# A change to a kernel

A Trainium2 kernel in Tile. Each change is traced through the code before it is run; then its result is given, and at the end why.

## The inputs

The reference program's inputs, by name, type and shape:

~~~text
x: float32 [2708, 512]
adj: float32 [2708, 2708]
L0_gnn_W: float32 [4, 128, 128]
L0_gnn_V: float32 [4, 2, 128, 1]
L0_gnn_enc_bn_gamma: float32 [512]
L0_gnn_enc_bn_beta: float32 [512]
L0_gnn_enc_mlp_W: float32 [512, 512]
L0_gnn_enc_mlp_b: float32 [512]
L0_gnn_enc_mlp_bn_gamma: float32 [512]
L0_gnn_enc_mlp_bn_beta: float32 [512]
L0_gnn_dec_mlp_W: float32 [512, 512]
L0_gnn_dec_mlp_b: float32 [512]
L0_gnn_dec_mlp_bn_gamma: float32 [512]
L0_gnn_dec_mlp_bn_beta: float32 [512]
L1_gnn_W: float32 [512, 512]
L1_gnn_b: float32 [512]
L2_gnn_weight: float32 [512, 512]
L2_gnn_bias: float32 [512]
L2_gnn_node_w: float32 [512, 1]
L2_gnn_edge_w: float32 [512, 512]
L3_gnn_Wq: float32 [512, 512]
L3_gnn_bq: float32 [512]
L3_gnn_Wk: float32 [512, 512]
L3_gnn_bk: float32 [512]
L3_gnn_Wv: float32 [512, 512]
L3_gnn_bv: float32 [512]
~~~

## The kernel

This version passes the check below. Parts that the changes do not touch are left out, as marked.

~~~python
from contextlib import ExitStack, nullcontext
import concourse.bass as bass
import concourse.tile as tile
from concourse import bass_isa, mybir
from concourse._compat import with_exitstack
from concourse.masks import make_identity
F32 = mybir.dt.float32
F32R = mybir.dt.float32r
BF16 = mybir.dt.bfloat16
U8 = mybir.dt.uint8
AF = mybir.ActivationFunctionType
ALU = mybir.AluOpType
AX = mybir.AxisListType
PSUM = bass.MemoryType.PSUM
P = 128
# ... lines 16 to 47 left out
):
    nc = tc.nc
    N, F = x.shape
    H = w0.shape[1]
    C = F // P
    NT = (N + P - 1) // P
    NFULL = N // P
    BLOCKS = [(i * P, min(P, N - i * P)) for i in range(NT)]
    BANK = 512
    Q = 32
    REST = N - NFULL * P
# ... lines 59 to 61 left out
    small = ctx.enter_context(tc.tile_pool(name="small", bufs=4))
# ... lines 63 to 95 left out
        st = small.tile([P, 6], F32, tag="ln_st", name="ln_st")
# ... lines 97 to 108 left out
    NHALF, HB, HP = 2, 3, 2
# ... lines 110 to 117 left out
    DR = P + 1
    PER = BANK // DR
# ... lines 120 to 123 left out
    TURNS = (NB + QUAD - 1) // QUAD
# ... lines 125 to 131 left out
    dram = ctx.enter_context(tc.tile_pool(name="dram", bufs=1, space=bass.MemoryType.DRAM))
# ... lines 133 to 139 left out
    pf = feats.enter_context(tc.tile_pool(name="feat", bufs=1, side="right"))
    with ExitStack() as l0:
        p0 = l0.enter_context(tc.tile_pool(name="l0", bufs=1))
# ... lines 143 to 168 left out
        def project(att, psum):
# ... lines 170 to 248 left out
            def rest(step):
                with tc.issue_after(step.ins):
                    for jt in range(AT_ONCE, NT):
                        values_of(jt)
                    for ci in range(HB, NCH):
                        c0, w = CHUNKS[ci]
                        f1c = att.tile([P, BW], F32, tag="rs", name="f1c")
                        f1_rows(ci, f1c)
                        nc.gpsimd.dma_start(f1_d[:, c0 : c0 + w], f1c[0 : 32 * H : 32, :w])
                    copies(xw[:, NT - 1].rearrange("p h e -> p (h e)"))
                    copies(f2h[:, NT - 1, :])
                    nc.vector.tensor_scalar(bm1, prm_sb[:, MB_DEC, :], 1.0, None, ALU.subtract)
# ... lines 261 to 271 left out
        def attention_pass(values, first, att, psum, finish, f1b=None, blocks=(), spread=None, rest=None):
# ... lines 273 to 288 left out
            def form(hf, p, jt, att, prepare, f1b, tv):
                h0, w = HSPAN[hf]
                j0, n = BLOCKS[jt]
                src = adjT if prepare else adj_d
# ... lines 293 to 321 left out
                for k in range(HP):
                    h = HP * p + k
                    with tc.issue_after(turn.ins) if turn else nullcontext():
                        tanh = nc.scalar.activation(
# ... lines 326 to 328 left out
                            bias=f2h[:n, jt, h : h + 1],
                            scale=0.5,
                        )
                ab = a[:n, :w].unsqueeze(1).to_broadcast([n, HP, w])
                step = nc.vector.scalar_tensor_tensor(tv, tv, GUARD, ab, ALU.add, ALU.mult)
                exp = nc.scalar.activation(tv, tv, AF.Exp, scale=0.5)
# ... lines 335 to 378 left out
                    psum.tile([P, HP, BANK], F32, tag=f"po{q}", name="po", bufs=1)
# ... lines 380 to 384 left out
                    psum.tile([P, BANK], F32, tag=f"psm{k}", name="po", bufs=1)
# ... lines 386 to 388 left out
            later = []
            loads = []
            opening = {}
            po = None
            turns, waiting, held = [], [], []
            parts = [(hf, p) for hf in range(NHALF) for p in range(H // HP)]
            steps = [(part, place) for part in parts for place in range(NT)]
            front = 2 if first else 0
            last_step, rb = None, None
            for k in range(len(steps) + front):
                if k < len(steps):
# ... lines 400 to 431 left out
                    kept = kept_d.get((hf, p, jt))
                    if kept is None or first:
                        rows = n if n == P else HR
                        last_step = form(hf, p, jt, att, prepare, f1b, t[:rows, :, :w])
                        if rest is not None:
                            rest(last_step)
                            rest = None
# ... lines 439 to 450 left out
                if po is None:
                    po = banks()
# ... lines 453 to 460 left out
                waiting.append(lambda a=(1, part, place, t): node_sums(*a))
# ... lines 462 to 475 left out
        def elu(pool, ps, w, bias=None, less=-1.0, dst=None, last=False):
# ... lines 477 to 486 left out
            dst = r if dst is None else dst
# ... lines 488 to 491 left out
        def batch_scale(stats, gamma, name, more=0):
# ... lines 493 to 496 left out
            scale = pf.tile([P, C], F32, name=f"{name}_scale")
            inv_std(scale, mv[:, :, 1], BN_EPS)
            nc.vector.tensor_tensor(scale, scale, prm_sb[:, gamma, :], ALU.mult)
            return scale, mv[:, :, 0]
        ready = [None]
        def batch_shift(scale, mean, beta, name):
            shift = pf.tile([P, C], F32, name=f"{name}_shift")
            nc.vector.tensor_tensor(shift, mean, scale, ALU.mult)
            ready[0] = nc.vector.tensor_tensor(shift, prm_sb[:, beta, :], shift, ALU.subtract)
            return shift
        def small_product(ps, w, v, row):
            for c in range(C):
                nc.tensor.matmul(
                    ps[:1, :F], v[:, c : c + 1], w[:, c, :], start=(c == 0), stop=(c == C - 1)
                )
            nc.vector.tensor_copy(row, ps[:1, :F])
# ... lines 513 to 522 left out
        bias = p0.tile([P, 2, C], F32, name="enc_bias")
        with (
            tc.tile_pool(name="att_a", bufs=2) as att,
            tc.tile_pool(name="ps_a", bufs=1, space=PSUM) as psum,
        ):
            f1b, blocks, spread, rest = project(att, psum)
            mlp_w = []
            ft = feat_tile("ft")
            def keep(hf, p, po, later):
                h0, w = HSPAN[hf]
                if hf == 0 and p == 0:
                    mlp_w.append(load_mlp(enc_wT, "enc_w"))
                kept = []
                all_rows = wide_tile(att, "rows").rearrange("p (k r d) -> p k r d", k=HP, d=P)
                for k in range(HP):
# ... lines 538 to 545 left out
                    for b, g in groups:
                        m = NODES[hf][g[0]][1]
                        src = po[k][b][:m, g[0] % PER * DR : (g[-1] % PER + 1) * DR]
                        src = src.rearrange("p (r e) -> p r e", e=DR)
                        own = rc[:m, g[0] : g[-1] + 1]
                        nc.vector.tensor_scalar(own, src[:, :, P], TINY, None, ALU.max)
                        nc.vector.reciprocal(own, own)
                        nc.vector.tensor_tensor(
                            rows[:m, g[0] : g[-1] + 1, :],
                            src[:, :, :P],
                            own.unsqueeze(2).to_broadcast([m, len(g), P]),
                            ALU.mult,
                        )
                    kept.append((rows, rc))
                def turn(k):
                    h = HP * p + k
                    rows, rc = kept[k]
                    for b in range(TURNS):
                        slots = range(b * QUAD, min(NB, (b + 1) * QUAD))
                        bank = po[1][(TURNS * k + b) % (HB + 1)]
# ... lines 566 to 586 left out
                        dst = ft[:, h, h0 + c0 : h0 + c0 + cw]
                        nc.vector.tensor_copy(dst, bank[:, :cw])
                        later.append(
                            lambda dst=dst, n=TURNS * hf + b: nc.vector.bn_stats(
                                stats[:, h, n, :], dst
# ... lines 592 to 594 left out
            attention_pass(xw, True, att, psum, keep, f1b, blocks, spread, rest)
# ... lines 596 to 602 left out
            for name, w in (("wq", wq), ("wk", wk)):
                for part in range(2):
                    tag = "z" if len(raws) == 3 else "a"
                    t = att.tile([P, HW], F32, tag=tag, name=name, bufs=1 if tag == "z" else 4)
                    t = t[:, : half * F].rearrange("p (c o) -> p c o", c=half)
# ... lines 608 to 613 left out
                    raws.append(t)
            for k, wt in enumerate((wqT, wkT)):
# ... lines 616 to 626 left out
        with (
            tc.tile_pool(name="att_c", bufs=1) as att,
            tc.tile_pool(name="ps_c", bufs=1, space=PSUM) as psum,
        ):
            mqk = emb[:, NT - 3 * C : NT - 2 * C, :]
            def merged(c):
                ps = psum.tile([P, F], F32, tag="misc", name="ps_m", bufs=2)
# ... lines 634 to 641 left out
                nc.scalar.activation(mqk[:, c, :], ps, AF.Copy, scale=qscale)
# ... lines 643 to 645 left out
            pm = small_product(
                psum.tile([P, F], F32, tag="misc", name="ps_shift", bufs=2),
# ... lines 648 to 651 left out
            nc.vector.tensor_tensor(bias[:, 0, :], pm, prm_sb[:, MB_ENC, :], ALU.add)
            nc.vector.tensor_scalar(bias[:, 1, :], bias[:, 0, :], 1.0, None, ALU.subtract)
            for c in range(C):
                if c % 2:
                    nc.scalar.activation(
                        enc_w[:, c, :], enc_w[:, c, :], AF.Copy, scale=scale1[:, c : c + 1]
                    )
                else:
                    nc.vector.tensor_scalar(
                        enc_w[:, c, :], enc_w[:, c, :], scale1[:, c : c + 1], None, ALU.mult
# ... lines 662 to 671 left out
            pu = small_product(
                psum.tile([P, F], F32, tag="misc", name="ps_u", bufs=2),
# ... lines 674 to 677 left out
            nc.scalar.activation(uq, pu, AF.Copy, scale=qscale)
            turned = 0
            for ci, (c0, w) in enumerate(CHUNKS):
                pss = []
                for o in range(C):
                    if o % HP == 0:
                        slot = (C * ci + o) // HP % HB
                        pair = psum.tile([P, HP, BANK], F32, tag=f"po{slot}", name="ps_mlp")
# ... lines 686 to 694 left out
                    pss.append(ps)
                for o in range(C):
                    dst = ft[:, o, c0 : c0 + w]
                    r = elu(
                        att, pss[o][:, :w], w, bias[:, 0, o : o + 1], bias[:, 1, o : o + 1]
                    )
                    nc.vector.scalar_tensor_tensor(
                        dst, dst, scale1[:, o : o + 1], r, ALU.mult, ALU.add
                    )
                    nc.vector.bn_stats(stats[:, o, ci, :], dst)
                while turned < NT and sum(BLOCKS[turned]) <= c0 + w:
                    j0, n = BLOCKS[turned]
# ... lines 707 to 709 left out
                    nc.scalar.copy(emb[:n, turned, :], tp[:n].rearrange("p c d -> p (c d)"))
                    turned += 1
# ... lines 712 to 720 left out
            def centre(pm):
# ... lines 722 to 734 left out
                for c in range(C):
                    nc.vector.scalar_tensor_tensor(
                        w1_held[:, c, :], pm, -1.0 / F, w1_held[:, c, :], ALU.mult, ALU.add
# ... lines 738 to 740 left out
            early = [ci for ci, (c0, w) in enumerate(PIECES) if C * (c0 + w) <= (NT - C) * F]
# ... lines 742 to 746 left out
            def decode(hf, p, po, rb):
# ... lines 748 to 756 left out
                last = p + 1 == H // HP
                final = last and hf == NHALF - 1
                def take(k, q):
                    h = HP * p + k
                    q0, qw = HCH[hf][q]
                    nc.vector.scalar_tensor_tensor(
                        t[:, h, q0 : q0 + qw],
                        po[HB * k + q][:, :qw],
                        scale2[:, h : h + 1],
                        rb[:, k, q0 : q0 + qw],
                        ALU.mult,
                        ALU.mult,
                    )
                def shifted(k, q):
# ... lines 771 to 773 left out
                    nc.vector.scalar_tensor_tensor(
                        y, y, shift2[:, h : h + 1], linked[:, q0 : q0 + qw], ALU.add, ALU.mult
                    )
                def turn(k, q):
# ... lines 778 to 780 left out
                    ps = po[HB * k + q]
# ... lines 782 to 784 left out
                    elu(att, ps[:, :qw], qw, dst=y)
                def mlp(q, o, st, wide, part=None):
                    q0, qw = HCH[hf][q]
                    nth = HB * hf + q
                    if part is not None:
                        q0, qw, nth = q0 + part * (qw // 2), qw // 2, nth + part
                    done = part in (None, 1)
# ... lines 792 to 806 left out
                    r = elu(
# ... lines 808 to 812 left out
                        dst=r,
                        last=final and q + 1 == HB and o + 1 == C and done,
                    )
                    st.setdefault("sums", []).append((t[:, o, q0 : q0 + qw], r, o, nth))
                    def add(dst, y, r, o, nth):
                        nc.vector.tensor_tensor(dst, y, r, ALU.add)
                        nc.vector.bn_stats(stats[:, o, nth, :], dst)
                    if not done:
                        y, r, o, nth = st["sums"].pop()
# ... lines 822 to 834 left out
                if not final:
# ... lines 836 to 838 left out
                    rest = [lambda k=k, q=q: after(k, q) for k in range(HP) for q in range(HB)]
                    for q in range(HB if last else 0):
                        st = {}
                        wide = q + 1 == HB
                        dest = spare if wide else rest
# ... lines 844 to 846 left out
                    return rest
# ... lines 848 to 862 left out
                for q in range(HB):
# ... lines 864 to 871 left out
                    if q == 0:
                        centre(po[0])
# ... lines 874 to 878 left out
                rest = [
# ... lines 880 to 884 left out
                wk_again = rest[0][:, : C * F].rearrange("p (c o) -> p c o", c=C)
                wq_again = rest[1][:, : C * P].rearrange("p (c o) -> p c o", c=C)
                mqk = rest[1][:, C * P : C * P + F]
                w1_sb = pf.tile([P, C, F], F32, tag="mlp_w", name="w1_sb")
                with tc.issue_after(last_dec[0].ins):
# ... lines 890 to 893 left out
                with tc.issue_after(last_dec[0].ins):
                    for o in range(C):
                        nc.tensor.matmul(
                            po[1],
# ... lines 898 to 902 left out
                nc.scalar.activation(mqk, po[1], AF.Copy, scale=qscale)
# ... lines 904 to 910 left out
        nc.vector.tensor_scalar(dsum, dsum, -1.0, float(N), ALU.mult, ALU.add)
# ... lines 912 to 915 left out
    with (
        tc.tile_pool(name="l1", bufs=1) as p1,
        tc.tile_pool(name="l1ps", bufs=2, space=PSUM) as psum,
        ExitStack() as main,
    ):
        hid_hi = p1.tile([P, NT, F], F32R, name="hid_hi")
        hid_lo = p1.tile([P, NT, F], F32R, name="hid_lo")
        nc.gpsimd.memset(hid_hi[:, NT - 1, :].bitcast(F32), 0.0)
        work = main.enter_context(tc.tile_pool(name="l1w", bufs=2))
        with tc.tile_pool(name="l1a", bufs=1) as pre:
# ... lines 926 to 928 left out
            turned = 0
            for ci, (c0, w) in enumerate(PIECES):
                for c in range(C):
                    cols = ot[:, c, c0 : c0 + w]
                    nc.scalar.activation(
                        cols,
                        cols,
                        AF.Identity,
                        bias=shift3[:, c : c + 1],
                        scale=scale3[:, c : c + 1],
                    )
                    nc.vector.tensor_tensor(cols, cols, x_held[ci][:, c, :], ALU.add)
                while turned < NT and sum(BLOCKS[turned]) <= c0 + w:
                    it = turned
                    i0, n = BLOCKS[it]
# ... lines 944 to 946 left out
                    ps = psum.tile([P, F], F32, tag="po1", name="ps_hid")
# ... lines 948 to 951 left out
                    nc.vector.tensor_scalar(less[:n], mean, rstd, -1.0, ALU.mult, ALU.mult)
                    nc.scalar.activation(xs[:n, it, :], rows, AF.Identity, bias=less[:n], scale=rstd)
                    full = pre.tile([P, F], F32, tag="full", name="full")
                    nc.vector.scalar_tensor_tensor(
                        full[:n], ps[:n], rstd, b1_sb[:n], ALU.mult, ALU.add
                    )
                    nc.scalar.copy(hid_hi[:n, it, :], full[:n])
                    nc.vector.tensor_tensor(
# ... lines 960 to 962 left out
                        ALU.subtract,
                    )
                    turned += 1
            nc.gpsimd.dma_start(hid_hi[Q : Q + REST, NT - 1, :], hid_lo[:REST, NT - 1, :])
        feats.close()
        l2_weights = ExitStack()
        pw2 = l2_weights.enter_context(tc.tile_pool(name="l2wt", bufs=1, side="right"))
        G = 4
        later = []
        for g in range(0, NT, G):
# ... lines 973 to 980 left out
            pos = {
                it: psum.tile([P, F], F32, tag=f"po{it - g}", name="ps_nb", bufs=1 + (it - g < 2))
                for it in group
            }
            for jt, (j0, m) in enumerate(BLOCKS):
                if later and jt % 4 == 3:
                    y, n = later.pop(0)
                    layer_norm(y, y, n)
                raw = work.tile([P, G * P], F32, tag="raw", name="raw", bufs=5)
                a = work.tile([P, G * P], F32R, tag="at", name="at", bufs=3)
# ... lines 991 to 994 left out
                with tc.issue_after(ready[0].ins) if g == 0 and jt < 5 else nullcontext():
# ... lines 996 to 999 left out
                for it in group:
                    n = BLOCKS[it][1]
                    at = a[:, (it - g) * P : (it - g) * P + n]
                    for k, half in enumerate(halves):
# ... lines 1004 to 1010 left out
            for it in group:
                n = BLOCKS[it][1]
                y = xs[:n, it, :]
                nc.vector.scalar_tensor_tensor(
                    y, pos[it][:n], rdeg[:n, it : it + 1], y, ALU.mult, ALU.add
                )
                later.append((y, n))
        last_rows = later
    featp = ctx.enter_context(tc.tile_pool(name="featp", bufs=1))
    GROUP = 2
    HF = F // 2
    assert NT % GROUP == 0 and NFULL == NT - 1 and HF == 2 * P
    GROUPS = [[g, g + 1] for g in range(0, NT, GROUP)]
    NG = len(GROUPS)
    REMNANT = NG - 1
    GSPAN = [(g[0] * P, sum(BLOCKS[it][1] for it in g)) for g in GROUPS]
    GW = GROUP * P
    x2_d = dram.tile([N, F], F32, name="x2_d")
    x3_d = dram.tile([N, F], F32, name="x3_d")
    v3_d = dram.tile([N, F], F32, name="v3_d")
# ... lines 1031 to 1034 left out
    def transpose_rows(psum, dst, rows, n, copy):
        tp = psum.tile([P, C, P], F32, tag="tp", name="tp")
        for c in range(C):
            nc.tensor.transpose(tp[:, c, :n], rows[:n, c * P : (c + 1) * P], ident[:n, :n])
        copy(dst, tp[:, :, :n])
    def project_wide(psum, w, xt, width, put):
        for o in range(C):
            ps = psum.tile([P, BANK], F32, tag="tp", name="ps_wide")
# ... lines 1043 to 1051 left out
    def softmax_layer(
        att, psum, later, keys, vals, query, score, weigh, load_rest, finish, mirror, tile_a, lag
    ):
        full, S, apart, vals4, po = vals
        def key_order(gi):
            half = NG // 2 + 1
            late = list(range(half)) + [REMNANT] + list(range(half, REMNANT))
            if not mirror:
                return late if gi else list(range(NG))
            early = [g for g in late if g < gi]
            late = [g for g in late if g >= gi]
            place = {g: (k + 0.5) / len(early) for k, g in enumerate(early)}
            place |= {g: (k + 0.5) / len(late) for k, g in enumerate(late)}
            order = sorted(place, key=place.get)
            assert order[0] != REMNANT
            return order
        kept = {
            (g, gi): dram.tile([GSPAN[gi][1], GW], F32, name=f"scores_{g}_{gi}")
            for gi in range(NG if mirror else 0)
            for g in range(gi)
        }
        def rows_of(g, dst, src):
            if g != REMNANT:
                return [(dst, src.rearrange("(b p) i -> p b i", p=P))]
            return [(dst[:, 0, :], src[:P]), (dst[:REST, 1, :], src[P:])]
        def load_a(a, gi, g):
            c0, w = GSPAN[gi]
            j0, m = GSPAN[g]
            src = adjT[j0 : j0 + m, c0 : c0 + w]
            if g != REMNANT:
                nc.sync.dma_start(a[:, :, :w], src.rearrange("(b p) i -> p b i", p=P))
                return a
            nc.vector.memset(a[:, 1, :], 0.0)
            nc.sync.dma_start(a[:, 0, :w], src[:P])
            for r in range(0, P, Q):
                nc.sync.dma_start(a[r : r + REST, 1, :w], src[P:])
            return a
        def turned(gi, g):
            return mirror and g < gi
        def fetch(t):
            gi, k = divmod(t, NG)
            if k == 0:
                states[gi] = {
                    "gi": gi, "e": [], "a": [], "wa": {}, "t": {}, "mx": {}, "count": [0, 0],
                    "order": key_order(gi),
# ... lines 1097 to 1104 stand in the diff
                load_a(a, gi, g)
                return
            i0, w = GSPAN[gi]
# ... lines 1108 to 1115 stand in the diff
            states[gi]["wa"][k] = load_a(a, gi, states[gi]["order"][k])
        def by_rows(g, *tiles):
            if g != REMNANT:
                return [tiles]
            return [[t[:, 0] for t in tiles], [t[:REST, 1] for t in tiles]]
        def running_max(st, k, kind):
            gi, g, e = st["gi"], st["order"][k], st["e"][k]
            w = GW if kind == "rows" else GSPAN[gi][1]
            part = gi if kind == "rows" else g
            seen = st["mx"].setdefault(kind, [])
            if not seen:
                seen.append(e)
                return
            if len(seen) == 1:
                seen.append(tile_mx(kind))
                src = seen[0]
                if kind == "columns" and g == REMNANT:
                    nc.vector.tensor_copy(seen[1][:, 1, :w], src[:, 1, :w])
            else:
                src = seen[1]
            for d, x, y in by_rows(part, seen[1], src, e):
                nc.vector.tensor_tensor(d[..., :w], x[..., :w], y[..., :w], ALU.max)
        def tile_mx(kind):
            if kind == "rows":
                return tile_a("mx")
            return att.tile([P, GROUP, GW], F32, tag="mx", name="mx", bufs=1)
# ... lines 1142 to 1148 stand in the diff
            c0, w = GSPAN[gi]
            e = st["e"][k]
            ps = psum.tile([P, GROUP, GW], F32, tag="ps_s", name="ps_s")
            own = mirror and g == gi and g != REMNANT
            def block(jb, i):
                j = BLOCKS[GROUPS[g][jb]][0]
                for c in range(C):
                    nc.tensor.matmul(
                        ps[:, jb, i:w],
# ... lines 1158 to 1166 left out
            if own:
                held = att.tile([P, GROUP, GW], F32, tag="x", name="s_own", bufs=4)
                nc.scalar.copy(held[:, 0, :P], ps[:, 0, P:])
            elif g == REMNANT:
                j = BLOCKS[NT - 1][0]
                parts = psum.tile([P, BANK], F32, tag="tp", name="ps_parts")
                for c in range(C):
                    nc.tensor.matmul(
                        parts[c * Q : (c + 1) * Q, :w],
# ... lines 1176 to 1180 left out
                nc.scalar.copy(e[:, 1, :w], parts[:, :w])
            else:
                block(1, 0)
            def rest():
                if own:
                    nc.tensor.transpose(ps[:, 1, :P], held[:, 0, :P], ident)
                elif g == REMNANT:
                    nc.tensor.matmul(
                        ps[:, 1, :w], quarters, e[:, 1, :w], start=True, stop=True
                    )
                if mirror and g > gi:
                    s = att.tile([P, GROUP, GW], F32, tag="x", name="s_raw", bufs=4)
# ... lines 1193 to 1199 stand in the diff
            rest()
        def largest(st):
            gi = st["gi"]
            w = GSPAN[gi][1]
            columns = st["mx"]["columns"]
            if len(columns) == 2:
                mx = columns[1]
                nc.vector.tensor_tensor(mx[:, 0, :w], mx[:, 0, :w], mx[:, 1, :w], ALU.max)
            else:
                e, mx = columns[0], tile_mx("columns")
                nc.vector.tensor_copy(mx[:, 0, :w], e[:, 0, :w])
                nc.vector.tensor_tensor(
                    mx[:REST, 0, :w], mx[:REST, 0, :w], e[:REST, 1, :w], ALU.max
                )
            tp = psum.tile([P, C, P], F32, tag="tp", name="tp_mx")
            nm = small.tile([P, GROUP], F32, tag="nm", name="nm")
            sizes = [BLOCKS[it][1] for it in GROUPS[gi]]
            runs = [(0, GROUP, P)] if gi != REMNANT else [(b, 1, n) for b, n in enumerate(sizes)]
            rows = st["mx"].get("rows")
            if rows:
                nr = small.tile([P, GROUP], F32, tag="nr", name="nr")
# ... lines 1221 to 1225 left out
            for b, n in enumerate(sizes):
# ... lines 1227 to 1235 left out
        def spread(st):
            gi, nm = st["gi"], st["nm"]
            w = GSPAN[gi][1]
            pb = psum.tile([P, BANK], F32, tag="tp", name="pb")
            for b, it in enumerate(GROUPS[gi]):
                n = BLOCKS[it][1]
# ... lines 1242 to 1245 left out
                    start=True,
                    stop=True,
                )
            st["nmax"] = att.tile([P, GW], F32, tag="nmax", name="nmax", bufs=1)
            nc.scalar.copy(st["nmax"][:, :w], pb[:, :w])
        def begin_exp(st, k):
            gi, g = st["gi"], st["order"][k]
            w = GSPAN[gi][1]
            if not turned(gi, g):
# ... lines 1255 to 1262 stand in the diff
                st["sums"] = small.tile([P, GROUP, NG], F32, tag="sums", name="sums", bufs=2)
# ... lines 1264 to 1273 stand in the diff
            e = st["e"][k]
            if turned(gi, g):
                ps = psum.tile([P, GROUP, GW], F32, tag="ps_s", name="ps_e")
                for jb in range(GROUP):
                    for b, it in enumerate(GROUPS[gi]):
                        n = BLOCKS[it][1]
                        nc.tensor.transpose(
                            ps[:, jb, b * P : b * P + n],
# ... lines 1282 to 1317 stand in the diff
            acc = st["acc"]
            nc.vector.tensor_tensor(acc[:, 0, :w], acc[:, 0, :w], acc[:, 1, :w], ALU.add)
            m = st["count"][0]
            pr = psum.tile([P, BANK], F32, tag="tp", name="pr")
            rs = small.tile([P, GROUP], F32, tag="rs", name="rs")
            for b, it in enumerate(GROUPS[gi]):
                n = BLOCKS[it][1]
                own = rs[:n, b : b + 1]
                nc.tensor.matmul(
                    pr[:n, b : b + 1],
                    acc[:, 0, b * P : b * P + n],
# ... lines 1329 to 1338 left out
            st["rs"] = rs
        def one_sum(st, k):
            gi, g = st["gi"], st["order"][k]
            w = GSPAN[gi][1]
            e = st["e"][k]
            last = k == NG - 1
            def product(bank, half, lhsT, rhs, rows=slice(0, P), first=None):
                nc.tensor.matmul(
                    po[bank][rows, half, :],
                    lhsT,
                    rhs,
                    start=(k == 0 and half == 0) if first is None else first,
                    stop=last,
                    skip_group_check=True,
                )
            if gi == REMNANT:
                i = [slice(0, P), slice(w - Q, w)]
                if g != REMNANT:
                    d = st["t"].pop(k).rearrange("p q i -> p (q i)")
                    v0, v1 = full[:, GROUP * g, :], full[:, GROUP * g + 1, :]
# ... lines 1359 to 1364 left out
                    for n, (half, x, v) in enumerate(terms):
                        product(0, half, x[:, i[0]], v, first=(k == 0 and n == 0))
                    for n, (half, x, v) in enumerate(terms):
# ... lines 1368 to 1370 left out
                else:
                    for jb, n in ((0, P), (1, REST)):
# ... lines 1373 to 1385 left out
            i1, i2 = slice(0, P), slice(P, GW)
            if g == REMNANT:
# ... lines 1388 to 1392 left out
                for n, (bank, half, i) in enumerate(((0, 1, i1), (2, 1, i2), (1, 1, i1), (3, 0, i2))):
                    own = slice(n * Q, n * Q + REST)
                    product(bank, half, e[own, 1, i], vals4[own])
                return
            t = st["t"].pop(k)
            v0, v1 = full[:, GROUP * g, :], full[:, GROUP * g + 1, :]
# ... lines 1399 to 1405 left out
        def end(st):
            gi, rs, r = st["gi"], st["rs"], st["r"]
            c = att.tile([P, GROUP, F], F32, tag="c", name="c", bufs=1)
            if gi == REMNANT:
                nc.scalar.copy(c[:, 1, :HF], po[1][:, 0, :])
                picked = psum.tile([P, BANK], F32, tag="tp", name="ps_po4")
                for n in range(C):
                    own = slice((n + 1) * Q - REST, (n + 1) * Q)
                    nc.tensor.matmul(
                        picked[:REST, n // 2 * HF : (n // 2 + 1) * HF],
# ... lines 1416 to 1420 left out
                parts = [po[0].rearrange("p h f -> p (h f)"), picked]
            else:
                at = [[c[:, b, h * HF : (h + 1) * HF] for h in range(2)] for b in range(GROUP)]
                add = lambda d, x, y: nc.vector.tensor_tensor(d, x, y, ALU.add)
                nc.scalar.copy(at[0][0], po[0][:, 0, :])
                add(at[1][1], at[0][0], po[1][:, 0, :])
                add(at[0][0], at[0][0], po[0][:, 1, :])
                add(at[0][1], at[1][1], po[2][:, 0, :])
                add(at[1][0], at[1][1], po[2][:, 1, :])
                add(at[1][1], at[0][1], po[2][:, 1, :])
                add(at[0][1], at[0][1], po[1][:, 1, :])
                add(at[1][0], at[1][0], po[3][:, 0, :])
                parts = [c[:, 0, :], c[:, 1, :]]
# ... lines 1434 to 1441 stand in the diff
                states[gi]["r"] = load_rest(gi)
            one_sum(states[gi], k)
            if k == NG - 1:
                end(states.pop(gi))
# ... lines 1446 to 1486 stand in the diff
    hT = key_tile("hT")
    l2_values = ExitStack()
    store = l2_values.enter_context(tc.tile_pool(name="store", bufs=1))
    sup = store.tile([P, NT, F], F32, name="sup")
    natt = const.tile([P, NT], F32, name="natt")
    nc.vector.memset(natt, -3.0e38)
    with (
        tc.tile_pool(name="l2w", bufs=2) as work,
        tc.tile_pool(name="l2ps", bufs=4, space=PSUM) as psum,
    ):
        PRE = [list(range(g, min(g + 3, NT))) for g in range(0, NT - 1, 3)]
        if NT % 3 == 1:
            PRE[-1].append(NT - 1)
        PW = sum(BLOCKS[it][1] for it in PRE[-1])
        for gi, group in enumerate(PRE):
            for y, n in last_rows if gi == 1 else ():
                layer_norm(y, y, n)
            c0, w = group[0] * P, sum(BLOCKS[it][1] for it in group)
            xt = work.tile([P, C, max(PW, 3 * P)], F32, tag="xt", name="xt_g")
            for b, it in enumerate(group):
                n = BLOCKS[it][1]
# ... lines 1508 to 1517 left out
            for b, it in enumerate(group):
                i0, n = BLOCKS[it]
                ps = psum.tile([P, F], F32, tag="pr", name="ps_sup")
# ... lines 1521 to 1529 left out
                xn = work.tile([P, F], F32, tag="xn", name="xn")
                nc.vector.scalar_tensor_tensor(
# ... lines 1532 to 1535 left out
                    ALU.mult,
                    ALU.mult,
# ... lines 1538 to 1540 left out
                nc.gpsimd.dma_start(x2_d[i0 : i0 + n], xs[:n, it, :])
        m1 = small.tile([P, 1], F32, tag="m1", name="m1")
        nc.vector.tensor_reduce(m1, natt, AX.X, ALU.max)
        m2 = small.tile([P, 1], F32, tag="m2", name="m2")
        nc.gpsimd.partition_all_reduce(m2, m1, P, bass_isa.ReduceOp.max)
        nc.vector.tensor_scalar(m2, m2, -1.0, None, ALU.mult)
        s1 = small.tile([P, 1], F32, tag="s1", name="s1")
        nc.scalar.activation(natt, natt, AF.Exp, bias=m2, accum_out=s1)
        s2 = small.tile([P, 1], F32, tag="s2", name="s2")
        nc.gpsimd.partition_all_reduce(s2, s1, P, bass_isa.ReduceOp.add)
# ... lines 1551 to 1557 stand in the diff
        tc.tile_pool(name="att_ps", bufs=2, space=PSUM) as psum,
    ):
        neg_big = att.tile([P, 1], F32, name="neg_big", bufs=1)
        nc.vector.memset(neg_big, NEG_BIG)
        later = []
        held = rows_tile("held").rearrange("p t f -> p (t f)")
        taken = [0]
        def room(size):
            taken[0] += size
            assert taken[0] <= NT * F
            return held[:, taken[0] - size : taken[0]]
        S = room(REMNANT * 3 * HF).rearrange("p (g k f) -> p g k f", g=REMNANT, k=3)
# ... lines 1570 to 1572 left out
        wv_sb = room(C * F).rearrange("p (c o) -> p c o", c=C)
        bv_sb = room(F)
        po = [
            psum.tile([P, GROUP, HF], F32, tag=f"po{b}", name="po", bufs=1) for b in range(4)
        ]
        vals = sup, S, apart, vals4, po
        def combine(g):
            v0, v1 = sup[:, GROUP * g, :], sup[:, GROUP * g + 1, :]
# ... lines 1581 to 1583 left out
            tt(S[:, g, 2, :], b11, b12, ALU.subtract)
            tt(S[:, g, 1, :], S[:, g, 0, :], b11, ALU.subtract)
            tt(b12, b21, S[:, g, 1, :], ALU.subtract)
        def combine_rest():
            v, few = sup[:, NT - 2, :], sup[:REST, NT - 1, :]
            nc.vector.tensor_tensor(apart, v[:, :HF], v[:, HF:], ALU.subtract)
            for n, half in enumerate((0, 1, 1, 0)):
                nc.gpsimd.dma_start(
                    vals4[n * Q : n * Q + REST], few[:, half * HF : (half + 1) * HF]
                )
            own = slice(3 * Q, 3 * Q + REST)
# ... lines 1595 to 1604 stand in the diff
            count = 3 if name == "a_score" else 1
# ... lines 1606 to 1612 stand in the diff
                if gi != REMNANT:
                    nc.sync.dma_start(
                        r, src[i0 : i0 + w].rearrange("(b p) f -> p b f", p=P)
                    )
# ... lines 1617 to 1622 stand in the diff
            i0, n = BLOCKS[it]
            nc.vector.tensor_tensor(rs, rs, natt[:n, it : it + 1], ALU.mult)
            nc.vector.scalar_tensor_tensor(y, po, rs, y, ALU.mult, ALU.add)
            def norm():
                layer_norm(y, y, n)
                transpose_rows(psum, hT[:, :, i0 : i0 + n], y, n, nc.scalar.copy)
# ... lines 1629 to 1638 stand in the diff
            att,
            psum,
            later,
            hT,
            vals,
            lambda gi: hT[:, :, GSPAN[gi][0] : GSPAN[gi][0] + GSPAN[gi][1]],
            masked,
            times_adj,
            load_rows(x2_d),
            finish2,
# ... lines 1649 to 1653 left out
        def weights3():
            for o in range(C):
                t = att.tile([P, C, P], F32, tag="x", name=f"mqk{o}", bufs=4)
                nc.sync.dma_start(t, mqk_d[o])
                mqk.append(t)
        def query(gi):
            c0, w = GSPAN[gi]
            q = queries[0].tile([P, C, GW], F32, tag="q", name="q", bufs=2)
            project_wide(
                psum,
                lambda c, o: mqk[o][:, c, :],
                lambda c: hT[:, c, c0 : c0 + w],
                w,
                lambda o, ps: nc.scalar.activation(
                    q[:, o, :w], ps, AF.Identity, bias=uq[:, o : o + 1]
                ),
            )
            return q[:, :, :w]
        def biased(e, ps, a):
            nc.vector.scalar_tensor_tensor(e, a, 2.0, ps, ALU.mult, ALU.add)
        def finish3(it, po, rs, y):
            i0, n = BLOCKS[it]
            nc.vector.scalar_tensor_tensor(y, po, rs, y, ALU.mult, ALU.add)
            def rest():
                layer_norm(y, y, n)
                queue = nc.sync if it in GROUPS[-1] else nc.gpsimd
                queue.dma_start(out[i0 : i0 + n, :], y)
            return [rest]
        step3, _ = softmax_layer(
            att,
            psum,
            later,
            hT,
            vals,
# ... lines 1688 to 1694 stand in the diff
            LAG,
        )
        def reload(g):
            i0, w = GSPAN[g]
            if g != REMNANT:
                nc.gpsimd.dma_start(
                    sup[:, GROUP * g : GROUP * (g + 1), :],
                    v3_d[i0 : i0 + w].rearrange("(b p) f -> p b f", p=P),
                )
            else:
                nc.gpsimd.dma_start(sup[:, NT - 2, :], v3_d[i0 : i0 + P])
                nc.gpsimd.dma_start(sup[:REST, NT - 1, :], v3_d[i0 + P : i0 + w])
        steps = NG * NG
# ... lines 1708 to 1710 left out
        nc.sync.dma_start(bv_sb, bv.partition_broadcast(P))
        final = [g for g in order2(REMNANT) if g != REMNANT]
        for t in range(start3 + steps + LAG):
            if t == steps:
                l2_only.close()
                queries.append(l3_only.enter_context(tc.tile_pool(name="l3q", bufs=1)))
# ... lines 1717 to 1723 left out
            if t == NG:
                combine_rest()
            k = t - (last2 - NG + 1)
            if 0 <= k < NG and order2(REMNANT)[k] != REMNANT:
                reload(order2(REMNANT)[k])
            if 2 <= k < NG + 2:
# ... lines 1730 to 1732 left out
            if later:
                later.pop(0)()
            if k == NG + 3:
                assert not later
                reload(REMNANT)
                combine_rest()
        for work in later:
# ... lines 1740 to 1742 left out
def _laid_out(i):
    import numpy as np
    def cols(v):
        return np.asarray(v).reshape(4, 128).T
# ... lines 1747 to 1759 left out
    return {
        "x": i["x"],
        "xT": np.asarray(i["x"]).T,
        "adj": i["adj"],
        "adjT": np.asarray(i["adj"]).T,
        "w0": w0.transpose(1, 0, 2),
        "w0T": w0.transpose(2, 0, 1),
        "v1": v[:, 0, :, 0].T,
        "v2": v[:, 1, :, 0].reshape(-1),
        "enc_wT": np.asarray(i["L0_gnn_enc_mlp_W"]).T,
        "dec_wT": np.asarray(i["L0_gnn_dec_mlp_W"]).T,
        "prm": np.stack([cols(i[n]) for n in prm], axis=1),
# ... lines 1772 to 1782 left out
def kernel(**inputs):
# ... lines 1784 to 1788 left out
    for name, a in _laid_out(inputs).items():
        a = np.ascontiguousarray(a)
        arrays[f"in_{name}_dram"] = a
        args.append(
            nc.dram_tensor(
                f"in_{name}_dram", a.shape, mybir.dt.from_np(a.dtype), kind="ExternalInput"
            ).ap()
        )
    args.append(
        nc.dram_tensor("out_0_dram", inputs["x"].shape, F32, kind="ExternalOutput").ap()
# ... lines 1799 to 1803 left out
~~~

## The check

Each version is built for the chip and then run in the instruction-level simulator with its race detector on. The run must end, and the outputs must be finite and agree with the reference within bounds. A version can fail by a data race, a semaphore race, a deadlock, NaN or inf, wrong values, a read of memory that it has not written, or a refusal by the build. The simulator fills memory that was never written with NaN and refuses most reads of bytes that still belong to an earlier tile. Tile gives a tile its slot at its first write; tiles of one tag take their slots in the order in which the code first writes them, while other ready work may be reordered; a deadlock over slots is found when the kernel is built. The race detector takes semaphore waits and drains, with what follows from them, as order. Queue order serves between TensorE's matmuls and transposes, except in the row-tile case below; on another engine it does not order a compute instruction's write after an earlier compute instruction's read, whatever the distance. It also counts as data races, when nothing orders them, two engines on one PSUM bank and 32-partition quadrant, reads included; two matmuls from different row tiles of one tiling mode into one bank and quadrant; and two Pool instructions in which different Q7 cores both read or both write the same 16 partitions, the cores being counted from each operand's start partition. A wait on an engine's compute instruction covers its earlier compute instructions. Most reads of SBUF or PSUM bytes last written under another tensor's name are refused, padding included.

## Change 1, to the kernel above

~~~diff
--- before.py
+++ after.py
@@ -1097,8 +1097,6 @@
                 }
             st = states[gi]
             g = st["order"][k]
-            e = att.tile([P, GROUP, GW], F32, tag="e", name="e", bufs=lag + 3)
-            st["e"].append(e)
             a = tile_a()
             st["a"].append(a)
             if not turned(gi, g):
@@ -1108,8 +1106,15 @@
             j0 = GSPAN[g][0]
             for dst, src in rows_of(gi, a, adj[i0 : i0 + w, j0 : j0 + GW]):
                 nc.sync.dma_start(dst, src)
-            for dst, src in rows_of(gi, e, kept[g, gi]):
-                nc.sync.dma_start(dst, src)
+        def fetch_scores(t):
+            gi, k = divmod(t, NG)
+            st = states[gi]
+            g = st["order"][k]
+            e = att.tile([P, GROUP, GW], F32, tag="e", name="e", bufs=lag + 3)
+            st["e"].append(e)
+            if turned(gi, g):
+                for dst, src in rows_of(gi, e, kept[g, gi]):
+                    nc.sync.dma_start(dst, src)
         def fetch_weights(t):
             gi, k = divmod(t, NG)
             a = att.tile([P, GROUP, GW], F32, tag="a", name="a_cols", bufs=4)
@@ -1142,7 +1147,7 @@
         def score_rows(st, k):
             gi, e, a = st["gi"], st["e"][k], st["a"][k]
             for x, y in by_rows(gi, e, a):
-                score(x, x, y)
+                last["scale"] = score(x, x, y)
             running_max(st, k, "rows")
         def score_products(st, k):
             gi, g = st["gi"], st["order"][k]
@@ -1193,7 +1198,9 @@
                     nc.scalar.copy(s, ps)
                     for dst, src in rows_of(g, s, kept[gi, g]):
                         nc.gpsimd.dma_start(src, dst)
-                score(e[:, :, :w], ps[:, :, :w], st["a"][k][:, :, :w])
+                done = score(e[:, :, :w], ps[:, :, :w], st["a"][k][:, :, :w])
+                if mirror:
+                    last["scale"] = done
                 running_max(st, k, "columns")
             if own or g == REMNANT:
                 return rest
@@ -1255,8 +1262,7 @@
                 e = st["e"][k][:, :, :w]
                 nm = st["nmax"][:, :w].unsqueeze(1).to_broadcast([P, GROUP, w])
                 nc.vector.tensor_tensor(e, e, nm, ALU.add)
-                nc.scalar.activation(e, e, AF.Exp)
-                return
+                return nc.scalar.activation(e, e, AF.Exp)
             m = st["count"][0]
             st["count"][0] += 1
             if m == 0:
@@ -1264,10 +1270,11 @@
             for b, it in enumerate(GROUPS[gi]):
                 n = BLOCKS[it][1]
                 e = st["e"][k][:n, b, :]
-                nc.scalar.activation(
+                done = nc.scalar.activation(
                     e, e, AF.Exp, bias=st["nm"][:n, b : b + 1],
                     accum_out=st["sums"][:n, b, m : m + 1],
                 )
+            return done
         def end_exp(st, k):
             gi, g = st["gi"], st["order"][k]
             w = GSPAN[gi][1]
@@ -1282,36 +1289,37 @@
                             e[:n, b, jb * P : (jb + 1) * P],
                             ident[:n, :n],
                         )
-                weigh(e[:, :, :w], ps[:, :, :w], st["wa"].pop(k)[:, :, :w])
+                done = weigh(e[:, :, :w], ps[:, :, :w], st["wa"].pop(k)[:, :, :w])
             else:
                 acc = st.get("acc")
                 if acc is None:
                     acc = st["acc"] = att.tile([P, GROUP, GW], F32, tag="acc", name="acc", bufs=1)
                     if g != REMNANT:
-                        nc.vector.tensor_copy(acc[:, :, :w], e[:, :, :w])
+                        done = nc.vector.tensor_copy(acc[:, :, :w], e[:, :, :w])
                     else:
                         nc.vector.tensor_copy(acc[:, 0, :w], e[:, 0, :w])
                         nc.vector.memset(acc[:, 1, :w], 0.0)
-                        nc.vector.tensor_copy(acc[:REST, 1, :w], e[:REST, 1, :w])
+                        done = nc.vector.tensor_copy(acc[:REST, 1, :w], e[:REST, 1, :w])
                 else:
                     for d, x in by_rows(g, acc, e):
-                        nc.vector.tensor_tensor(d[..., :w], d[..., :w], x[..., :w], ALU.add)
+                        done = nc.vector.tensor_tensor(d[..., :w], d[..., :w], x[..., :w], ALU.add)
                 if weigh:
-                    weigh(e[:, :, :w], e[:, :, :w], st["wa"].pop(k)[:, :, :w])
+                    done = weigh(e[:, :, :w], e[:, :, :w], st["wa"].pop(k)[:, :, :w])
             if g != REMNANT:
                 t = att.tile([P, 2 * GROUP, P], F32, tag="T", name="T", bufs=2)
                 if gi == REMNANT:
                     d = t.rearrange("p q i -> p (q i)")[:, :w]
-                    nc.vector.tensor_tensor(d, e[:, 1, :w], e[:, 0, :w], ALU.subtract)
+                    done = nc.vector.tensor_tensor(d, e[:, 1, :w], e[:, 0, :w], ALU.subtract)
                 else:
                     q = e.rearrange("p j (i c) -> p (j i) c", c=P)
                     sub = lambda d, x, y: nc.vector.tensor_tensor(d, x, y, ALU.subtract)
                     sub(t[:, 0:2, :], q[:, 1:4:2, :], q[:, 0:2, :])
                     sub(t[:, 2, :], q[:, 3, :], t[:, 0, :])
-                    sub(t[:, 3, :], q[:, 2, :], t[:, 2, :])
+                    done = sub(t[:, 3, :], q[:, 2, :], t[:, 2, :])
                 st["t"][k] = t
             if k == NG - 1:
                 row_sums(st)
+            return done
         def row_sums(st):
             gi = st["gi"]
             w = GSPAN[gi][1]
@@ -1434,8 +1442,9 @@
             for b, it in enumerate(GROUPS[gi]):
                 n = BLOCKS[it][1]
                 later.extend(finish(it, parts[b][:n], rs[:n, b : b + 1], r[:n, b, :]))
-        states = {}
+        states, last = {}, {}
         total = NG * NG
+        ahead = AHEAD if mirror else 1
         def sum_step(t):
             gi, k = divmod(t, NG)
             if k == NG - 2:
@@ -1446,41 +1455,56 @@
         def at(t):
             return (states[t // NG], t % NG) if 0 <= t < total else (None, None)
         def step(t):
-            for u in range(AHEAD) if t == 0 else ():
+            for u in range(ahead) if t == 0 else ():
                 fetch(u)
-            if 0 <= t + AHEAD < total:
-                fetch(t + AHEAD)
-            if weigh and 0 <= t + AHEAD + 1 - lag < total:
-                fetch_weights(t + AHEAD + 1 - lag)
+            if 0 <= t + ahead < total:
+                fetch(t + ahead)
+            for u in range(1) if t == 0 else ():
+                fetch_scores(u)
+            if 0 <= t + 1 < total:
+                fetch_scores(t + 1)
             front = t + 2 - lag
+            if weigh and 0 <= front < total:
+                fetch_weights(front)
+            def behind(*which):
+                stack = ExitStack()
+                for name in which if mirror else ():
+                    if name in last:
+                        stack.enter_context(tc.issue_after(last[name].ins))
+                return stack
             st, k = at(front)
             opens = k == 0
             if st and not opens:
-                begin_exp(st, k)
+                with behind("scale"):
+                    last["exp"] = begin_exp(st, k)
             before, kb = at(front - 1)
             if before:
-                end_exp(before, kb)
+                last["formed"] = end_exp(before, kb)
             now, kn = at(t)
             rest = None
             if now:
                 g = now["order"][kn]
                 if kn == 0:
                     now["q"] = query(now["gi"])
-                if turned(now["gi"], g):
-                    score_rows(now, kn)
-                else:
-                    rest = score_products(now, kn)
+                with behind("exp", "formed"):
+                    if turned(now["gi"], g):
+                        score_rows(now, kn)
+                    else:
+                        rest = score_products(now, kn)
             early = opens and turned(st["gi"], st["order"][0])
             if early:
-                begin_exp(st, 0)
+                with behind("scale"):
+                    last["exp"] = begin_exp(st, 0)
             if 0 <= t - lag < total:
                 sum_step(t - lag)
             if rest:
-                rest()
+                with behind("formed"):
+                    rest()
             if opens:
                 spread(st)
                 if not early:
-                    begin_exp(st, 0)
+                    with behind("scale"):
+                        last["exp"] = begin_exp(st, 0)
             if now and kn == NG - 1:
                 largest(now)
         return step, key_order
@@ -1551,7 +1575,7 @@
         nc.vector.reciprocal(s2, s2)
         nc.vector.tensor_scalar(natt, natt, s2, None, ALU.mult)
     l2_weights.close()
-    AHEAD = 1
+    AHEAD = 2
     LAG = NG + 2
     with (
         tc.tile_pool(name="att", bufs=2) as att,
@@ -1595,10 +1619,13 @@
             nc.gpsimd.dma_start(less4[own], few[:, HF:])
             nc.vector.tensor_tensor(vals4[own], vals4[own], less4[own], ALU.subtract)
         def masked(e, ps, a):
-            nc.scalar.activation(a, a, AF.Identity, bias=neg_big[: a.shape[0]], scale=1.0e30)
+            done = nc.scalar.activation(
+                a, a, AF.Identity, bias=neg_big[: a.shape[0]], scale=1.0e30
+            )
             nc.vector.scalar_tensor_tensor(e, a, NEG_BIG, ps, ALU.max, ALU.min)
+            return done
         def times_adj(d, e, a):
-            nc.vector.tensor_tensor(d, e, a, ALU.mult)
+            return nc.vector.tensor_tensor(d, e, a, ALU.mult)
         l2_only, l3_only = ExitStack(), ExitStack()
         rows_pool = l2_only.enter_context(tc.tile_pool(name="l2rows", bufs=1))
         def tile2(name="a_score"):
@@ -1606,7 +1633,7 @@
             return rows_pool.tile([P, GROUP, GW], F32, tag=name, name=name, bufs=count)
         def tile3():
             return att.tile([P, GROUP, GW], F32, tag="a", name="a_cols", bufs=4)
-        def load_rows(src):
+        def load_rows(src, bias=None):
             def load(gi):
                 i0, w = GSPAN[gi]
                 r = att.tile([P, GROUP, F], F32, tag="r", name="r", bufs=1)
@@ -1617,6 +1644,10 @@
                 else:
                     nc.sync.dma_start(r[:, 0, :], src[i0 : i0 + P])
                     nc.sync.dma_start(r[:REST, 1, :], src[i0 + P : i0 + w])
+                if bias is not None:
+                    for b, it in enumerate(GROUPS[gi]):
+                        x = r[: BLOCKS[it][1], b, :]
+                        nc.vector.tensor_tensor(x, x, bias[: x.shape[0]], ALU.add)
                 return r
             return load
         def finish2(it, po, rs, y):
@@ -1629,10 +1660,9 @@
             def project():
                 ps = psum.tile([P, F], F32, tag="tp", name="ps_v")
                 project_rows(ps, hT[:, :, i0 : i0 + n], wv_sb, n)
-                v = att.tile([P, F], F32, tag="T", name="v3", bufs=2)
+                v = att.tile([P, F], F32, tag="x", name="v3", bufs=4)
                 nc.scalar.copy(v[:n], ps[:n])
                 nc.gpsimd.dma_start(v3_d[i0 : i0 + n], v[:n])
-                nc.gpsimd.tensor_tensor(y, y, bv_sb[:n], ALU.add)
                 nc.gpsimd.dma_start(x3_d[i0 : i0 + n], y)
             return [norm, project]
         step2, order2 = softmax_layer(
@@ -1688,7 +1718,7 @@
             query,
             biased,
             None,
-            load_rows(x3_d),
+            load_rows(x3_d, bv_sb),
             finish3,
             False,
             tile3,
~~~

### Trace

1. Hunks in order.
- `fetch`: the `e` tile (tag "e", `bufs=lag + 3`) leaves it; the `a` tile stays.
- `fetch_scores`: new; allocates `e` and loads it from `kept[g, gi]`.
- `score_rows`, `score_products`, `begin_exp`, `end_exp`: return or record the instruction last issued in `last`.
- `step`: `ahead` is 2 for the mirrored layer and 1 otherwise; `fetch_weights(front)`; `behind(...)` adds order edges.
- `AHEAD = 2`; `masked` and `times_adj` return instructions.
- `load_rows(src, bias)`: adds `bias` to `r` on the Vector engine; layer 3 passes `bv_sb`.
- `finish2.project`: `v` goes from tag "T" (`bufs=2`) to tag "x" (`bufs=4`), and the Pool add of `bv_sb` is gone.

2. Does `fetch_scores` find its state? At t = 0 with ahead = 2, `fetch(0)`, `fetch(1)` and `fetch(2)` run, then `fetch_scores(0)` and `fetch_scores(1)`. At t = NG-2 the call `fetch(NG)` has k = 0 and makes `states[1]`; `fetch_scores(NG)` comes a step later. With ahead = 1, `fetch(t + 1)` stands directly before `fetch_scores(t + 1)`. At the end both are bounded by `< total`. The list `st["e"]` still grows in order of k, so `st["e"][k]` is right. Closed by `st = states[gi]` always following the making of that entry.

3. Do three "a_score" slots suffice with ahead = 2? `count = 3 if name == "a_score" else 1`. At step t, `fetch(t + 2)` writes tile t+2, while t and t+1 are live. Tile t-1 was last read by `score_rows` or `rest` in step t-1, earlier in the code. A middle trip, t = 7: tiles 7, 8, 9 live, tile 6 released. The REMNANT case writes first with `nc.vector.memset(a[:, 1, :], 0.0)`, which waits on the same release, also behind it. Three suffice. The tile of running maxima takes its own tag "mx".

4. Can the `e` slots deadlock? Allocation runs to t+1 exactly as before, and `one_sum` at t-lag is the last reader. Live are t-lag to t+1, lag+2 tiles, under `bufs=lag + 3`. The weights: the old index `t + AHEAD + 1 - lag` with AHEAD = 1 equals `t + 2 - lag`, which is `front`. No change of count.

5. Can the added edges form a cycle or meet None? Each edge goes to an instruction traced earlier. In the mirrored layer `masked` and `times_adj` return their instruction, `begin_exp` returns an activation on both paths, and `end_exp` sets `done` in the `weigh` branch or in each accumulator branch. `biased` returns None, but `if mirror:` guards the record and `behind` is empty for layer 3. `score_rows` runs only where `turned` is true, hence only when mirrored. The local `last = k == NG - 1` in `one_sum` hides the dictionary only there. The edges are legal.

6. Is the bias moved correctly? Before, y became y + bv before being stored to `x3_d`; layer 3 loaded that as its residual. Now x3 is stored bare and `x = r[: BLOCKS[it][1], b, :]` gains `bias[: x.shape[0]]`. `x3_d` goes only to `load_rows(x3_d, bv_sb)` in the printed lines. For REMNANT the slices are 128 and REST rows, both loaded. `bv_sb` is a slice of `held`, filled by `nc.sync.dma_start(bv_sb, bv.partition_broadcast(P))` before the loop. Both operands of the add start at partition 0, in one quadrant, so the Vector hazard in the Trainium skill's "VectorE: DVE Perf Modes" page does not arise. The values agree.

7. Who else owns tag "x"? Size first: [P, F] with F = 2·HF = 512 is 512 floats, and [P, GROUP, GW] is 2·256 = 512, so the slot fits. Users are `s_own`, `s_raw` (both only when mirrored), now `v3`, and in `weights3`:
`t = att.tile([P, C, P], F32, tag="x", name=f"mqk{o}", bufs=4)` for `o in range(C)`.
C = F/P = 4, so `weights3` takes all four slots. These tiles are not short-lived: `query` reads `mqk[o][:, c, :]` once per group of layer 3, and its last reader is the query of group NG-1, at layer-3 step NG·(NG-1). Until then no "x" slot is free.

8. Is a `v3` first written after the `mqk` tiles? Layer 2's lag is on a left-out line; `LAG = NG + 2` is the one that `range(start3 + steps + LAG)` and step3 use. With it, group REMNANT ends in layer 2 at steps + NG + 1, which fits `last2`. Its four closures (norm, project, norm, project) pop one per t, about last2 to last2 + 3. `assert not later` at k == NG + 3 is t = last2 + 4, in agreement. So two `project` calls fall near steps + NG + 2 and steps + NG + 4.
The call of `weights3` and the value of `start3` are left out. The printed shape bears on them: `queries` gets its pool at `t == steps`; layer 3's first group uses `list(range(NG))` with REMNANT last, which suits keys of REMNANT that arrive while that group is scored; `reload` feeds `sup` during layer 2's last NG sums. If layer 3 starts a few steps after `steps`, its first query needs all four `mqk` loads before last2. Only a `weights3` placed after last2 + 3 would escape.

9. What then holds what? `v3` for block NT-2 is the fifth tile after mqk0..mqk3, so `nc.scalar.copy(v[:n], ps[:n])` waits for the release of mqk0, which waits for the query of layer 3's group NG-1. That query needs room in "q" (`bufs=2`), whose earlier tiles are read by scores of earlier groups. Those scores need "e" slots, `lag + 3` of them, freed only by `one_sum`. Layer 3's `one_sum` for REMNANT reads `sup[:, NT - 2, :]` and what `combine_rest` derives from it, reloaded from `v3_d[i0 : i0 + P]`, which is written by the DMA from that same `v`. The ring closes: v3 → mqk release → late query → e slots → sums → reload → v3. In code order too, the ScalarE copy stands ahead of the later queries' ScalarE activations, and the Trainium skill's "PSUM" page states that the ScalarE queue is strict FIFO.

10. Did the old code have this ring? There `v3` took tag "T", whose tiles are read by `one_sum` and then dropped, so no long holder existed; "x" had no writer after layer 2's scores except the four weights. The new tag is what joins the two lifetimes. During layer 2 proper, the early `v3` tiles share "x" with `s_own` and `s_raw`, all short-lived; no ring there.

11. Weighing. The fetch split, the three "a_score" slots, the order edges and the moved bias all close. The fault is the fifth user of a four-slot tag wholly held by weights: it does not depend on the schedule, and the allocator should find it when the kernel is built. The only doubt is the unseen place of `weights3` and value of `start3`. The forecast is a deadlock over the slots of tag "x".

Verdict before the run: it deadlocks (chance of passing: 10 in 100).

### Result

The version deadlocked.

~~~text
DeadlockException: Deadlock detected!
Tile a_cols_13737 (needed by I-13738, InstDMACopy from kernel.py::1082) is waiting for a slot of tag 'a' of pool 'att' (bufs=4); all of that tag's slots are held by a_cols_13654, a_cols_13671, a_cols_13673, a_cols_13717.
Tile v3_13550 (needed by I-13551, InstTensorCopy from kernel.py::1664) is waiting for a slot of tag 'x' of pool 'att' (bufs=4); all of that tag's slots are held by mqk0_13429, mqk1_13431, mqk2_13433, mqk3_13435.
Tile r_14474 (needed by I-14475, InstDMACopy from kernel.py::1641) is waiting for a slot of tag 'r' (without tag= or offset=, a tile's tag is its name) of pool 'att' (bufs=1); all of that tag's slots are held by r_13888.
Tile ps_wide_13678 (needed by I-13679, InstMatmult from kernel.py::1044) is waiting for a slot of tag 'tp' of pool 'att_ps' (bufs=2); all of that tag's slots are held by ps_v_13545, ps_v_13615.
If the tiles on a line above must be live at the same time, raise bufs= for their tag or give some of them another tag.
  line 1830, in kernel: with tile.TileContext(nc) as tc:
~~~

## Trying a fix

Steps 7 to 9 found this fault. The message's second line is step 9's wait: v3_13550, at line 1664, wants a slot of tag "x" (bufs=4), all held by mqk0_13429 to mqk3_13435. The lines on "a", "r" and "tp" are likely followers.

~~~diff
--- before.py
+++ after.py
@@ -1661,5 +1661,5 @@
                 ps = psum.tile([P, F], F32, tag="tp", name="ps_v")
                 project_rows(ps, hT[:, :, i0 : i0 + n], wv_sb, n)
-                v = att.tile([P, F], F32, tag="x", name="v3", bufs=4)
+                v = att.tile([P, F], F32, tag="T", name="v3", bufs=2)
                 nc.scalar.copy(v[:n], ps[:n])
                 nc.gpsimd.dma_start(v3_d[i0 : i0 + n], v[:n])
~~~

In tag "T" each earlier tile ends its life in `one_sum` or in the store to `v3_d`, both ahead of the next `v3` in the code, so the wait points backwards. Both shapes hold 512 floats, so no space is added. The new order edges also point backwards. What remains is a second fault in the split fetch, those edges or the moved bias, hidden so far because the build stopped; a pass is the likelier outcome. Chance of passing: 86 in 100.

The patched version passed the check.

The run confirms that with `v3` in tag "T" no wait over slots closes and no hidden fault shows; the patched version was not run on a chip. It cures the fault, giving up only the move of `v3` to "x". Tag "T" `bufs=2` is again shared with `end_exp`.

Not every earlier "T" tile ends ahead of `v3`: `one_sum(states[gi], k)` reads the one formed in the same step a step later. The second slot serves `v3`.

The 'tp' line is likely a link of the ring, not only a follower. A tag of their own for the tiles of `weights3` is another place, given room.

## Why change 1 failed

A tag has `bufs` slots, and a tile waits until one of them is released. When all are held, at least one release must therefore not hang on work that needs the waiting tile, directly or through another slot. The rule comes from the message and the code.

Before the change `v3` had tag "T", whose other tiles `one_sum` consumes a step after `end_exp` forms them. No weights lived there, so a slot came free without any later `query`.

On a chip. The build stops while the instructions are being ordered, so no program exists and nothing reaches a chip.

The trace in hindsight. Steps 7 to 9 decided it. Step 1 is false in "the instruction last issued": `masked` returns the activation, and a `scalar_tensor_tensor` is issued after it. Step 9 routes its ring through "e" slots and `reload`. The message names no 'e' line and shows a shorter link that the trace missed, 'tp' held by two `ps_v` tiles; no run tested the longer ring. Step 9 also takes the waiting `v3` to be that of block NT-2 without support: with the lag of step 8, group NG-2 ends at steps + 1, so its two `project` calls fall near steps + 2 and steps + 4, before those of the last group, and the message does not name the block. Its appeal to the ScalarE queue is not needed. Step 8 rested on left-out lines for layer 2's lag, `start3` and the call of `weights3`. The result settles that the `mqk` tiles held their slots before `v3_13550`. The bias move, the split fetch and the order edges also stand in the patched version.

To carry over. When a tile moves to another tag, list every tile of that tag with its last reader, those made in other phases included. Then check whether long-lived ones can fill all `bufs` slots while the new tile holds up something that their last reader needs, such as a PSUM slot.
